# A change to a kernel

A Trainium2 kernel in raw Bass. Each change is traced through the code before it is run; then its result is given, and at the end why.

## The inputs

From the reference program:

~~~python
kernel_name = 'mk_adaln_d1_jaxref_r8_c929d4'
~~~

The reference program's inputs, by name, type and shape:

~~~text
L0_attn_x: float32 [16, 256, 128]
L0_attn_ln1_w: float32 [128]
L0_attn_Wq: float32 [128, 128]
L0_attn_Wk: float32 [128, 128]
L0_attn_Wv: float32 [128, 128]
L0_attn_rel_bias: float32 [32, 16]
L0_attn_scale: float32 [16]
L0_attn_Wo: float32 [128, 128]
L0_attn_ln2_w: float32 [128]
L0_attn_W1: float32 [128, 512]
L0_attn_W2: float32 [512, 128]
L0_ffn_gate_w: float32 [32, 128]
L0_ffn_w1: float32 [32, 128, 96]
L0_ffn_w3: float32 [32, 128, 96]
L0_ffn_w2: float32 [32, 96, 128]
L0_ffn_e_bias: float32 [32]
L0_c: float32 [16, 128]
L0_wmod: float32 [128, 768]
~~~

## The kernel

This version passes the check below. Parts that the changes do not touch are left out, as marked.

~~~python
from contextlib import ExitStack
import numpy as np
import concourse.bass as bass
from concourse import mybir
ALU = mybir.AluOpType
ACT = mybir.ActivationFunctionType
F32 = mybir.dt.float32
BF16 = mybir.dt.bfloat16
I32 = mybir.dt.int32
U32 = mybir.dt.uint32
AX_X = mybir.AxisListType.X
RMAX = bass.bass_isa.ReduceOp.max
P = 128
NB, SEQ, D = 16, 256, 128
TPB = SEQ // P
NT = NB * TPB
H, HD = 16, 8
# ... lines 18 to 22 left out
SAFE = 80.0
RL = 3 * P
UNITS = H // 2
HW = SEQ + P
UW = 2 * HW
# ... lines 28 to 37 left out
S_A, S_B = 0, 2
PRE, CTX = 4, 6
def bucket_one_hot():
    out = np.zeros((NBUCKET, RL), np.float32)
# ... lines 42 to 50 left out
def build(nc, x, ln1_w, Wq, Wk, Wv, rel_bias, scale, Wo, ln2_w, W1, W2, gate_w, w1, w3, w2, e_bias, c, wmod,
          onehot, out):
    ctx = ExitStack()
    with ctx:
        def sb(name, shape, dt=F32):
            return ctx.enter_context(nc.sbuf_tensor(name, shape, dt))
        def sem(name):
            return ctx.enter_context(nc.semaphore(name))
# ... lines 59 to 61 left out
        dist_row = dram("dist_row", (H, RL))
        dist_rep = dram("dist_rep", (H, P, RL))
# ... lines 64 to 82 left out
        scol = sb("scol", [H, 1])
# ... lines 84 to 87 left out
        relb = sb("relb", [NBUCKET, H])
        flagf = sb("flagf", [P, 4])
        flagi = sb("flagi", [1, 4], I32)
# ... lines 91 to 94 left out
        X = sb("X", [P, NT, D])
        Y = sb("Y", [P, NT, D])
        BIAS = sb("BIAS", [P, UNITS, UW])
        w13 = BIAS[:, :, :].rearrange("p u w -> p (u w)")
# ... lines 99 to 115 left out
        head_of = sb("head_of", [P, H])
# ... lines 117 to 121 left out
        V = [sb(f"V{i}", [P, TPB, H, 32]) for i in range(2)]
        NARG = 2 * TPB * H + TPB
        arg = sb("arg", [P, NARG])
        rs = sb("rs", [P, NARG])
        nt1 = sb("nt1", [P, NARG])
        nt2 = sb("nt2", [P, NARG])
        em = sb("em", [P, TPB])
        L = [sb(f"L{i}", [P, UW]) for i in range(2)]
        LM = sb("LM", [P, UW])
        PR = [sb(f"PR{i}", [P, UW]) for i in range(4)]
        YT = sb("YT", [P, H // 4, SEQ])
        rden = sb("rden", [P, TPB, H])
# ... lines 134 to 138 left out
        zt = XH
        hid_flat = [hid[i][:, :, :].rearrange("p c t -> p (c t)") for i in range(2)]
        mrow = hid_flat[1][0:NB, 0:6 * D].rearrange("b (m d) -> b m d", m=6)
# ... lines 142 to 147 stand in the diff
        H2T = [PR[i][:, SEQ:2 * SEQ] for i in range(2)]
        th = [sb(f"th{i}", [P, TPB, NE]) for i in range(2)]
        score = sb("score", [P, TPB, NE])
# ... lines 151 to 181 left out
        xg = [PR[i][:, 0:XG * DW].rearrange("p (j w) -> p j w", w=DW) for i in range(4)]
        xgT = [V[1][:, i, :, :].rearrange("p h s -> p (h s)") for i in range(2)]
        sg = [L[i][:, 0:XG * INNER] for i in range(2)]
# ... lines 185 to 195 left out
        PS = ctx.enter_context(nc.psum_tensor("PS", [P, 8, 512], F32))
        names = """ld_c ld_wm ident_ready ld_x0 ld_x ld_w ld_v ld_b ld_e pool_c pool_s pool_n
            sc_act sc_dve sc_pe md_pe md_dve wr_mod ld_moda0 ld_moda ld_mod gt_pe gt_dve dr_pe dr_dve wr_dist
            rep_dist0 rep_dist1 rep_dist2 rep_dist3 ld_bias0 ld_bias1 ld_bias2 ld_bias3 bias0
# ... lines 200 to 206 stand in the diff
             cnt_pe zero_ready zero_done  x_rows0 x_rows1 x_rows2 x_rows3  tv_pe tv_ready t_ready tw_pe tw_ready
            xt_pe xt_ev gu_pe sg_act a_dve at_pe at_act y_pe y_ev yst0 yst1 settled
             acc_s sum_s acc_ready ost0 ost1 ost2 ost3 ks_pe scat0 scat1 h2_copies""".split()
# ... lines 210 to 212 left out
        def at(b, *batches):
            return isinstance(b, int) and b in batches
        def bank(b, n=512, m=0):
            return PS[:, b, m:m + n]
# ... lines 217 to 229 left out
        def settle(eng):
            eng.sem_inc(s["settled"], 1)
        class Steps:
            def __init__(self, eng, name, start=0, alone=False):
                self.eng, self.sem, self.n, self.at, self.alone = eng, s[name], start, 0, alone
# ... lines 235 to 238 left out
            def wait(self):
                self.eng.wait_ge(self.sem, self.at + self.n)
                if self.alone:
                    settle(self.eng)
# ... lines 243 to 259 left out
        def mean_var(dve, step, n=NT, mean=mean, var=var, tmp=rstd, st1=st1, st2=st2):
            step.wait()
            step(dve.tensor_tensor(st1[:, 0:n], stats[:, 0:n, 1], stats[:, 0:n, 4], ALU.add))
            step(dve.tensor_tensor(st2[:, 0:n], stats[:, 0:n, 1], stats[:, 0:n, 4], ALU.subtract))
# ... lines 264 to 269 left out
        def load_many(engine, table, at, top, n=8):
            return nc.values_load_multi_w_load_instructions(
                table[:, bass.ds(at, n)], engines=[engine], min_val=0, max_val=top,
# ... lines 273 to 282 left out
        def _(sp):
# ... lines 284 to 287 left out
            sp.dma_start(scol[:, :], scale.rearrange("(h a) -> h a", a=1)).then_inc(s["ld_b"], 16)
            sp.dma_start(srep[:, :], scale.rearrange("(h a b) -> h a b", a=1, b=1).to_broadcast([H, HD, 1])
# ... lines 290 to 295 left out
            sp.wait_ge(s["dr_dve"], 2)
            sp.dma_start(dist_row, drow[:, :]).then_inc(s["wr_dist"], 16)
            sp.wait_ge(s["wr_mod"], 16)
            def rows_of_mod(first, n):
                return bass.AP(mod_rows.tensor, first * 6 * D, [[0, P], [6 * D, n], [1, 2 * D]])
            sp.dma_start(moda[:, 0:4, :, :].rearrange("p b m d -> p b (m d)"), rows_of_mod(0, 4)).then_inc(s["ld_moda0"], 16)
            sp.wait_ge(s["wr_dist"], 16)
            def replicate(j):
                sp.dma_start(dist_rep[j::QH, :, :].rearrange("h p l -> p h l"),
                             bass.AP(dist_row.tensor, j * RL, [[0, P], [QH * RL, QH], [1, RL]])
                             ).then_inc(s[f"rep_dist{j}"], 16)
            def skew(j):
                sp.wait_ge(s[f"rep_dist{j}"], 16)
                heads = BIAS[:, 2 * j:2 * j + 2, :].rearrange("p u (i w) -> p (u i) w", w=HW)
                for first, w in ((0, SEQ), (SEQ, P)):
                    src = bass.AP(dist_rep.tensor, j * P * RL + P, [[RL - 1, P], [QH * P * RL, QH], [1, w]])
                    sp.dma_start(heads[:, :, first:first + w], src).then_inc(s[f"ld_bias{j}"], 16)
# ... lines 313 to 322 left out
            for dst, src in (*((wo[g * QH * HD:(g + 1) * QH * HD, :], Wo.rearrange("(c g d) n -> g c d n", c=QH, g=QH)[g])
# ... lines 324 to 326 left out
                             (ebias[:, :], e_bias.rearrange("(a e) -> a e", a=1).to_broadcast([P, NE])),
# ... lines 328 to 330 left out
            sp.dma_start(bass.AP(xs.tensor, 0, [[DW, P], [REGION * DW, NE + 1], [1, DW]]),
                         pad_row[:, :].unsqueeze(1).to_broadcast([P, NE + 1, DW])).then_inc(s["zero_done"], 16)
# ... lines 333 to 335 left out
            sp.wait_ge(s["l_ready"], NB * UNITS + 2)
# ... lines 337 to 347 left out
            first, second = rows_at(0), rows_at(2)
            sp.wait_ge(s["scat0"], 16 * NT * TOPK // 2)
            sp.wait_ge(s["scat1"], 16 * NT * TOPK // 2)
            load_pair(first, 0)
# ... lines 352 to 367 left out
        def _(pool):
# ... lines 369 to 400 left out
            nqk = 2 * TPB * H
            STEPS_N = 15
            def scale_h(b, par):
                pool.wait_ge(s["xh_ready"], b + 1)
                settle(pool)
                pool.tensor_tensor(HB[par][:, :, :], XH[:, :, :], moda[:, bass.ds(b, 1), 1, :].to_broadcast([P, TPB, D]),
                                   ALU.mult).then_inc(s["h_scaled"], 1)
            def shift_h(b, par):
                pool.wait_ge(s["h_scaled"], b + 1)
                settle(pool)
                pool.tensor_tensor(HB[par][:, :, :], HB[par][:, :, :],
                                   moda[:, bass.ds(b, 1), 0, :].to_broadcast([P, TPB, D]), ALU.add).then_inc(s["h_ready"], 1)
            def keep_h(b, par):
                pool.wait_ge(s["h_ready"], b + 1)
                settle(pool)
                pool.tensor_copy(tok(Y, b, 0, TPB), HB[par][:, :, :]).then_inc(s["h_kept"], 1)
            def h_rows(b, par):
                if b >= 2:
                    pool.wait_ge(s["hT_ready"], b - 1)
                    settle(pool)
# ... lines 421 to 423 left out
            def squares(b, par):
                pool.wait_ge(s["raw_done"], b + 1)
                settle(pool)
# ... lines 427 to 429 left out
            def norms(b, hb=None, par=None):
                step = Steps(pool, "pool_n", alone=True)
                step.at = (b - 1) * STEPS_N
                pool.wait_ge(s["ss_ready"], b + 1)
                settle(pool)
                step(pool.tensor_scalar(em[:, :], arg[:, nqk:], KQ_EPS, None, ALU.mult))
                step.wait()
                step(pool.tensor_tensor(arg[:, 0:nqk].rearrange("p (q t h) -> p q t h", q=2, t=TPB),
                                        nt1[:, 0:nqk].rearrange("p (q t h) -> p q t h", q=2, t=TPB),
                                        em[:, :].unsqueeze(1).unsqueeze(3).to_broadcast([P, 2, TPB, H]), ALU.add))
# ... lines 440 to 442 left out
                for i in range(3):
                    step.wait()
                    step(pool.tensor_tensor(nt1[:, :], rs[:, :], rs[:, :], ALU.mult))
# ... lines 446 to 448 left out
                    step(pool.tensor_tensor(nt2[:, :], nt1[:, :], arg[:, :], ALU.mult))
# ... lines 450 to 452 left out
                    step(pool.tensor_scalar(nt1[:, :], nt2[:, :], -0.5, 1.5, ALU.mult, ALU.add))
# ... lines 454 to 456 left out
                    last = step(pool.tensor_tensor(rs[:, :], rs[:, :], nt1[:, :], ALU.mult))
                step.wait()
                pool.sem_inc(s["rs_done"], 1)
                assert step.n == STEPS_N, step.n
            def values(b, par):
                pool.wait_ge(s["rs_done"], b + 1)
                if not at(b, 0):
                    pool.wait_ge(s["pv_done"], (b - 1) * 4 + 2)
                settle(pool)
# ... lines 466 to 470 left out
            def row_max(b, units):
                with pool.If(big == 1):
                    for u in units:
                        pool.wait_ge(s["g_in"], b * UNITS + u + 1)
                        settle(pool)
                        pool.partition_all_reduce(LM[:, :], L[u % 2][:, :], P, RMAX).then_inc(s["g_max"], 1)
            def sequence(b, par, left=NB):
# ... lines 478 to 481 left out
                if left >= 2:
                    squares(b + 2, par)
                    if left >= 4:
                        pool.wait_ge(s["hT_ready"], b + 3)
                        settle(pool)
# ... lines 487 to 489 left out
                row_max(b, range(4, UNITS))
            pool.wait_ge(s["ld_moda0"], 16)
            settle(pool)
# ... lines 493 to 499 left out
            settle(pool)
            norms(1, 3, 1)
            pool.wait_ge(s["flag_ready"], 1)
            big = pool.value_load(flagi[0:1, 0:1], min_val=0, max_val=1)
            pool.wait_ge(s["ld_moda"], 16)
            settle(pool)
# ... lines 506 to 512 left out
            def scatter(g, first=False):
                for j in range(GROUP):
# ... lines 515 to 517 left out
                    settle(pool)
# ... lines 519 to 524 left out
                    if not first or j > 0:
                        pool.wait_ge(s[f"scat{(j + 1) % 2}"], (g * GROUP + j + 1) // 2 * (TPB * TOPK * 16))
                        pool.sem_inc(s["h2_free"], 1)
            pool.wait_ge(s["zero_done"], 16)
            pool.sem_inc(s["h2_free"], GROUP)
            scatter(0, first=True)
            with pool.Fori(1, NB // GROUP) as g:
                scatter(g)
            def y_rows(i, par):
                pool.wait_ge(s["y_ev"], i + 1 + 2)
                settle(pool)
# ... lines 536 to 543 left out
        def _(act):
            xv = x.rearrange("b (t p) d -> p (b t) d", p=P)
            act.dma_start(X[:, 0:8, :], xv[:, 0:8, :]).then_inc(s["ld_x0"], 16)
            act.sem_inc(s["exp_done"], 2)
            act.wait_ge(s["ld_c"], 16)
# ... lines 549 to 554 stand in the diff
                    act.wait_ge(s["qkv_done"], b - 1)
                act.activation(hT[par][:, :], bank(CTX, SEQ), ACT.Copy)
                for t in range(TPB):
                    last = act.activation(hsq[:, t, :], HB[par][:, t, :], ACT.Square, accum_out=ssq[par][:, t:t + 1])
                last.then_inc(s["hT_ready"], 1)
            def raw(b, par):
                act.wait_ge(s["qkv_done"], b + 1)
                act.activation(RAW[par][:, :, :], PS[:, PRE:PRE + TPB, 0:3 * D], ACT.Copy).then_inc(s["raw_done"], 1)
            def qk_heads(b, par):
                act.wait_ge(s["qkt_done"], 2 * b + 1)
                act.activation(KT[par], bank(PRE, SEQ, SEQ), ACT.Copy)
                for j in range(2):
                    last = act.activation(QM[par][:, j, 0:SEQ - 1], bank(PRE, SEQ - 1, 1), ACT.Identity,
# ... lines 568 to 577 stand in the diff
                    act.wait_ge(s["o2_done"], b)
                v = bank(CTX + half).rearrange("p (g t) -> p g t", t=SEQ)
                act.activation(YT[:, 2 * half:2 * half + 2, 1:SEQ], v[:, :, 0:SEQ - 1], ACT.Copy)
                act.activation(YT[:, 2 * half:2 * half + 2, 0:1], v[:, :, SEQ - 1:SEQ], ACT.Copy
                               ).then_inc(s["yt_ready"], 1)
            def yn_T(b):
                act.wait_ge(s["o4_done"], b + 1)
                act.activation(YNT[:, :], bank(CTX + 1, SEQ), ACT.Copy).then_inc(s["ynt_ready"], 1)
            def sequence(b, par, first=False, left=NB):
                exp(b, 0)
                exp(b, 1)
                if not first:
# ... lines 590 to 599 left out
                if not first:
# ... lines 601 to 614 left out
            sequence(0, 0, first=True)
# ... lines 616 to 623 left out
            def stage(b, n):
                act.wait_ge(s["y_ready"], b + 1)
                if not at(b, 0, 1):
# ... lines 627 to 631 left out
            def relu(b, n):
                act.wait_ge(s["m_hid"], b + 1)
                act.activation(hid[n % 2][:, :, :].rearrange("p (a c) t -> p a (c t)", a=2), PS[:, 1:3, :],
                               ACT.Relu).then_inc(s["relu_act"], 1)
            def normal(b, n, k):
                act.wait_ge(s["ln_ready"], k + 1)
                act.wait_ge(s["h2_free"], b + 1)
                for t in range(TPB):
                    c_ = (n % 2) * TPB + t
                    last = act.activation(H2[n][:, t, :], tok1(X, b, t), ACT.Identity, bias=nmr_g[:, c_:c_ + 1],
                                          scale=rstd_g[:, c_:c_ + 1])
                last.then_inc(s["xn_ready"], 1)
            def routed(b, n):
# ... lines 645 to 647 left out
                act.activation(th[n % 2][:, :, :].rearrange("p t e -> p (t e)"), bank(5, TPB * NE),
                               ACT.Tanh, scale=0.5).then_inc(s["r_th"], 1)
                act.activation(ROWS[n][:, :, 1:TOPK, 0:D], H2[n].unsqueeze(2).to_broadcast([P, TPB, TOPK - 1, D]),
# ... lines 651 to 669 left out
            act.wait_ge(s["o2_done"], NB)
# ... lines 671 to 673 left out
            def silu(i, par):
                act.wait_ge(s["gu_pe"], i + 1)
                act.wait_ge(s["a_dve"], i + 1)
                act.activation(sg[par].rearrange("p (a b i) -> p a b i", a=2, b=2),
                               PS[:, 2 + 2 * par:4 + 2 * par, 0:4 * INNER]
                               .rearrange("p a (b g i) -> p a b g i", b=2, g=2)[:, :, :, 0, :],
                               ACT.Silu).then_inc(s["sg_act"], 1)
            def a_T(i, par):
                act.wait_ge(s["at_pe"], i + 1)
                act.wait_ge(s["y_pe"], i + 1)
                act.activation(aT[par][0:INNER, :], PS[0:INNER, 2 + 2 * par, :], ACT.Copy).then_inc(s["at_act"], 1)
            act.sem_inc(s["at_act"], 2)
# ... lines 686 to 702 left out
        def _(pe):
            pe.sem_inc(s["pv_done"], 2)
# ... lines 705 to 709 left out
            pe.matmul(PS[0:NB, 2, :], scT[:, :], wm[:, 0:4 * D], start=True, stop=True)
            pe.matmul(PS[0:NB, 1, 0:2 * D], scT[:, :], wm[:, 4 * D:6 * D], start=True, stop=True).then_inc(s["md_pe"], 1)
            pe.wait_ge(s["ld_b"], 64)
            pe.matmul(PS[0:H, 3, 0:RL], relb[:, :], oneh[:, :], start=True, stop=True).then_inc(s["dr_pe"], 1)
# ... lines 714 to 716 left out
            def h_T(b, par):
                pe.wait_ge(s["h_ready"], b + 1)
                if not at(b, 0):
                    pe.wait_ge(s["hT_ready"], b)
                if not at(b, 0, 1, 2):
                    pe.wait_ge(s["yt_ready"], 2 * (b - 3) + 1)
# ... lines 723 to 725 left out
            def qkv(b, par):
                pe.wait_ge(s["hT_ready"], b + 1)
                if at(b, 1):
                    pe.wait_ge(s["raw_done"], 1)
                elif not at(b, 0):
                    pe.wait_ge(s["qkt_act"], b - 1)
                    pe.wait_ge(s["qkt_dve"], b - 1)
# ... lines 733 to 746 left out
            def pair(b, par, j):
                if j == 0:
# ... lines 749 to 755 stand in the diff
                for quad in range(QH):
                    r = slice(quad * QH * HD, (quad + 1) * QH * HD)
                    last = pe.matmul(bank(S_A + quad, P, SEQ), KT[par][r, P:SEQ], QM[par][r, j, P:SEQ],
                                     start=True, stop=True)
                    if quad == 1:
# ... lines 761 to 767 stand in the diff
                    if not at(b, 0):
                        pe.wait_ge(s["yt_ready"], 2 * b - 1)
                if g == 2 and not at(b, 0):
                    pe.wait_ge(s["y_ready"], b)
                dst = bank(CTX + g // 2, SEQ, (g % 2) * SEQ)
                for j in range(4):
                    h, pr = 4 * g + j, PR[(2 * g + j // 2) % 4]
                    o = dst[32 * j:32 * j + 32, :]
                    pe.matmul(o, V[par][:, 0, h, :], pr[:, (j % 2) * HW:(j % 2) * HW + SEQ],
                              start=True, stop=False, skip_group_check=True)
                for j in range(4):
                    h, pr = 4 * g + j, PR[(2 * g + j // 2) % 4]
                    o = dst[32 * j:32 * j + 32, :]
                    last = pe.matmul(o[:, P:SEQ], V[par][:, 1, h, :], pr[:, (j % 2) * HW + SEQ:(j % 2 + 1) * HW],
                                     start=False, stop=True, skip_group_check=True)
                last.then_inc(s["pv_done"], 1)
            def ctx_T(b, heads=None):
                pe.wait_ge(s["yt_ready"], 2 * b + 2)
                if heads is not None:
                    pe.wait_ge(s["qkt_act"], heads)
                    pe.wait_ge(s["qkt_dve"], heads)
                for t in range(TPB):
                    for g in range(H // 4):
                        last = pe.transpose(bank(PRE + t, P, g * P), YT[:, g, t * P:(t + 1) * P], ident[:, :])
                last.then_inc(s["o2_done"], 1)
            def yn_T(b):
                pe.wait_ge(s["o3_done"], b + 1)
                for t in range(TPB):
                    last = pe.transpose(bank(CTX + 1, P, t * P), YN[:, t, :], ident[:, :])
                last.then_inc(s["o4_done"], 1)
# ... lines 798 to 802 left out
            def sequence(b, par, first=False, left=NB):
                if not first:
# ... lines 805 to 813 left out
                if not first:
                    ctx_T(b - 1, b + 2 if left >= 1 else NB)
                pair(b, par, 3)
                if not first:
# ... lines 818 to 820 left out
                if not first:
# ... lines 822 to 832 left out
            sequence(0, 0, first=True)
# ... lines 834 to 839 left out
                sequence(NB - 1 - left, left % 2 ^ 1, left=left)
            products(NB - 1, 1, 3)
# ... lines 842 to 848 stand in the diff
                for t in range(TPB):
                    last = pe.transpose(bank(0, P, t * P), YS[n % 2][:, t, :], ident[:, :])
# ... lines 851 to 875 left out
            def count(at, left, right, start=False):
                for k in range(TOPK):
                    last = pe.matmul(bank(6, NE, at * NE), left[:, :], right[:, k, :], start=start and k == 0, stop=True,
# ... lines 879 to 883 left out
            def ranks(b, n):
                pe.wait_ge(s["r_mask"], b + 1)
                if not at(b, 0):
                    all_before(n + 1)
                    count(1, rest, OH[(n + 1) % 2][:, 1, :, :])
                count(0, tri, OH[n % 2][:, 0, :, :], start=at(b, 0))
# ... lines 890 to 916 left out
            for j in range(4):
                last = pe.matmul(PS[0:1, 1, j * P:(j + 1) * P], tv[:, j:j + 1], ident[:, :], start=True, stop=True)
            last.then_inc(s["tv_pe"], 1)
            for j in range(2):
                last = pe.matmul(bank(0, P, j * P), skip[:, j:j + 1].to_broadcast([P, P]), ident[:, :], start=True, stop=True)
# ... lines 922 to 932 left out
            def gate_up(i, par, experts):
                pe.wait_ge(s["xt_ev"], i + 1 + 2)
                pe.wait_ge(s["at_act"], i + 1)
                settle(pe)
# ... lines 937 to 941 left out
            def a_T(i, par):
                pe.wait_ge(s["a_dve"], i + 1 + 2)
                for j in range(XG):
                    last = pe.transpose(PS[0:INNER, 2 + 2 * par, j * P:(j + 1) * P], aa[par][:, j * INNER:(j + 1) * INNER],
                                        ident[:, :])
                last.then_inc(s["at_pe"], 1)
            def down(i, par, experts):
                pe.wait_ge(s["at_act"], i + 1 + 2)
                pe.wait_ge(s["y_ev"], i + 1)
                settle(pe)
# ... lines 952 to 955 left out
            pe.sem_inc(s["y_pe"], 2)
            def experts(i, n):
                return load_many(mybir.EngineType.PE, e_of, i * XG, NE - 1, n * XG)
            def eight_steps(i, turn, now=None, ahead=None, left=XSTEPS):
                first = now is not None
                if first:
# ... lines 962 to 966 left out
                for n in range(8):
# ... lines 968 to 973 left out
                    if not first or n > 0:
# ... lines 975 to 978 left out
            begin, ahead = experts(0, 1), experts(1, 1)
            rows_T(0, 0, 0)
            rows_T(1, 1, 0)
            gate_up(0, 0, begin)
            eight_steps(0, 0, begin, ahead)
# ... lines 984 to 990 left out
            for b in range(NB):
                if summed_on_pe(b):
# ... lines 993 to 999 left out
                    if b + len(G) < NB:
                        pe.wait_ge(s["ks_pe"], n + 1)
                        pe.sem_inc(s[f"g_free{r}"], 1)
                    n += 1
        @block.vector
        def _(dve):
            st = Steps(dve, "dve_s")
            dve.sem_inc(s["l_ready"], 2)
            dve.sem_inc(s["z_done"], 1)
            dve.sem_inc(s["xt_ev"], 2)
            dve.sem_inc(s["a_dve"], 2)
            dve.sem_inc(s["y_ev"], 2)
            def layer_stats(first, n):
                for i in range(first, first + n):
                    last = dve.bn_stats(stats[:, i, :], X[:, i, :])
                st(last)
            def layer_roots(first, n):
                r = slice(first, first + n)
                st.wait()
                st(dve.tensor_tensor(st1[:, r], stats[:, r, 1], stats[:, r, 4], ALU.add))
                st(dve.tensor_tensor(st2[:, r], stats[:, r, 1], stats[:, r, 4], ALU.subtract))
# ... lines 1021 to 1031 left out
            nqk = 2 * TPB * H
            def x_hat(b):
                if not at(b, 0):
                    dve.wait_ge(s["h_scaled"], b)
                for t in range(TPB):
                    last = dve.tensor_scalar(XH[:, t, :], tok1(X, b, t), mean[:, bass.ds(b * TPB + t, 1)],
                                              rstd[:, bass.ds(b * TPB + t, 1)], ALU.subtract, ALU.mult)
                last.then_inc(s["xh_ready"], 1)
            def sums(b, par):
                dve.wait_ge(s["sq_done"], b + 1)
                dve.tensor_reduce(nt1[:, 0:nqk], sq[:, :].rearrange("p (n d) -> p n d", d=HD), AX_X, ALU.add)
                dve.tensor_scalar(arg[:, nqk:], ssq[par][:, :], 1.0 / D, RMS_EPS, ALU.mult, ALU.add
                                  ).then_inc(s["ss_ready"], 1)
            def normalize_qk(b, par):
                dve.wait_ge(s["rs_done"], b + 1)
                for t in range(TPB):
                    last = dve.tensor_tensor(
                        QKN[:, :].rearrange("p (q t h d) -> p q t h d", q=2, t=TPB, h=H)[:, :, t, :, :],
                        RAW[par][:, t, 0:2 * D].rearrange("p (q h d) -> p q h d", q=2, h=H),
                        rs[:, 0:nqk].rearrange("p (q t h) -> p q t h", q=2, t=TPB)[:, :, t, :].unsqueeze(3)
                        .to_broadcast([P, 2, H, HD]), ALU.mult)
                last.then_inc(s["qn_done"], 1)
            def q_heads(b, par):
                dve.wait_ge(s["qkt_done"], 2 * b + 2)
                dve.tensor_tensor(QM[par][:, 2:QH, 0:SEQ - 1],
# ... lines 1057 to 1081 stand in the diff
                dve.reciprocal(rden[:, :, :], v[:, :, :, HD]).then_inc(s["c_s"], 1)
                dve.wait_ge(s["c_s"], b + 1)
                dve.tensor_tensor(YN[:, :, :].rearrange("p t (h d) -> p t h d", d=HD), v[:, :, :, 0:HD],
                                  rden[:, :, :].unsqueeze(3).to_broadcast([P, TPB, H, HD]), ALU.mult).then_inc(s["o3_done"], 1)
            def y_rows(b):
# ... lines 1087 to 1091 left out
                for t in range(TPB):
                    last = dve.bn_stats(stats[:, bass.ds(b * TPB + t, 1), :].rearrange("p a s -> p (a s)"), tok1(Y, b, t))
                if at(b, NB - 1):
# ... lines 1095 to 1129 stand in the diff
                    y_rows(b - 1)
            dve.memset(drow[:, 0:P], MASKED).then_inc(s["dr_dve"], 1)
            dve.wait_ge(s["sc_act"], 1)
# ... lines 1133 to 1140 left out
            dve.tensor_copy(mrow[:, 0:4, :].rearrange("b m d -> b (m d)"), PS[0:NB, 2, :])
            st(dve.tensor_copy(mrow[:, 4:6, :].rearrange("b m d -> b (m d)"), PS[0:NB, 1, 0:2 * D]))
# ... lines 1143 to 1148 left out
            st(dve.tensor_scalar(gg, gg, 0.0, 2.0, ALU.is_ge, ALU.mult))
            st(dve.tensor_scalar(cc, cc, 1.0, None, ALU.add))
            st.wait()
# ... lines 1152 to 1158 stand in the diff
            dve.wait_ge(s["gt_pe"], 1)
            dve.tensor_scalar(wqkv[:, :], wqkv[:, :], ln1[:, 0:1], None, ALU.mult)
            dve.tensor_copy(gateT[:, :], bank(4, NE)).then_inc(s["gt_dve"], 1)
            dve.wait_ge(s["ident_ready"], 1)
            st(dve.tensor_reduce(head_of[:, :], ident[:, :].rearrange("p (h d) -> p h d", h=H), AX_X, ALU.add))
            st.wait()
            st(dve.tensor_reduce(hmask[:, :], head_of[:, :].rearrange("p (c j) -> p j c", j=QH), AX_X, ALU.add))
            st.wait()
            st(dve.tensor_scalar(hmask[:, :], hmask[:, :], srep[:, 0:1], None, ALU.mult))
# ... lines 1168 to 1190 stand in the diff
            sums(0, 0)
            dve.wait_ge(s["ss_ready"], 1)
            st(dve.tensor_scalar(em[:, :], arg[:, nqk:], KQ_EPS, None, ALU.mult))
            st.wait()
            st(dve.tensor_tensor(arg[:, 0:nqk].rearrange("p (q t h) -> p q t h", q=2, t=TPB),
                                 nt1[:, 0:nqk].rearrange("p (q t h) -> p q t h", q=2, t=TPB),
                                 em[:, :].unsqueeze(1).unsqueeze(3).to_broadcast([P, 2, TPB, H]), ALU.add))
            st.wait()
            rsqrt(dve, st, rs[:, :], arg[:, :], nt1[:, :], nt2[:, :])
            st.wait()
            dve.sem_inc(s["rs_done"], 1)
# ... lines 1202 to 1207 left out
            dve.wait_ge(s["flag_ready"], 1)
            big = dve.value_load(flagi[0:1, 0:1], min_val=0, max_val=1)
            sequence(0, 0, first=True)
            dve.wait_ge(s["ld_v"], 16 * 9)
            dve.tensor_scalar(w1s[:, :], w1s[:, :], ln2[:, 0:1], None, ALU.mult).then_inc(s["w1_scaled"], 1)
            with dve.Fori(0, 5) as two:
                b = two * 2 + 1
                sequence(b, 1)
# ... lines 1216 to 1221 stand in the diff
            mean_var(dve, st)
            st.wait()
            st(dve.tensor_tensor(st1[:, :], mean[:, :], mean[:, :], ALU.mult))
# ... lines 1225 to 1231 left out
            def mlp_out(b, n, j):
                step = Steps(dve, "m_s")
                step.at = b * STEPS_M
# ... lines 1235 to 1240 left out
                step(dve.tensor_tensor(zt[:, :, :], zt[:, :, :], modb[:, bass.ds(b, 1), 0, :].to_broadcast([P, TPB, D]),
# ... lines 1242 to 1245 left out
                settle(dve)
# ... lines 1247 to 1250 left out
            def group_stats(g, n):
                step = Steps(dve, "rg_s")
                step.at = g * STEPS_G
# ... lines 1254 to 1262 left out
            def modulated(b, n):
                step = Steps(dve, "h_s")
                step.at = b
                dve.wait_ge(s["xn_ready"], b + 1)
                step(dve.tensor_tensor(H2[n], H2[n], modb[:, bass.ds(b, 1), 2, :].to_broadcast([P, TPB, D]), ALU.mult))
                step.wait()
                dve.tensor_tensor(H2[n], H2[n], modb[:, bass.ds(b, 1), 1, :].to_broadcast([P, TPB, D]),
                                  ALU.add).then_inc(s["h2_ready"], 1)
            ids = nt1[:, 0:TPB * TOPK]
            oht = OHT[:, :, :, :].rearrange("p t k e -> p (t k) e")
            def pick(b, j):
                step = Steps(dve, "rt_s")
                step.at = b * STEPS_R
# ... lines 1276 to 1278 left out
                step(dve.tensor_tensor(sel[:, :, :], score[:, :, :], ebias[:, :].unsqueeze(1).to_broadcast([P, TPB, NE]), ALU.add))
                step.wait()
                settle(dve)
# ... lines 1282 to 1285 left out
                settle(dve)
# ... lines 1287 to 1292 left out
                dve.tensor_tensor(OH[j % 2][:, :, :, :].rearrange("p t k e -> p (t k) e"),
                                  iota_e[:, :].unsqueeze(1).to_broadcast([P, TPB * TOPK, NE]),
                                  ids.unsqueeze(2).to_broadcast([P, TPB * TOPK, NE]), ALU.is_equal
                                  ).then_inc(s["r_mask"], 1)
                dve.wait_ge(s["r_mask"], b + 1)
                step(dve.tensor_tensor(OHT[:, :, :, :], OH[j % 2][:, :, :, :],
                                       score[:, :, :].unsqueeze(2).to_broadcast([P, TPB, TOPK, NE]), ALU.mult))
                step.wait()
                step(dve.tensor_reduce(rk[:, :], oht, AX_X, ALU.add))
                step.wait()
                step(dve.tensor_reduce(wsum[:, :], rk[:, :].rearrange("p (t k) -> p t k", t=TPB), AX_X, ALU.add))
# ... lines 1304 to 1306 left out
                dve.tensor_tensor(ROWS[j][:, :, :, D],
                                  rk[:, :].rearrange("p (t k) -> p t k", t=TPB),
                                  wsum[:, :].unsqueeze(2).to_broadcast([P, TPB, TOPK]), ALU.mult)
                assert step.n == STEPS_R - 2, step.n
            def place(b, j):
                step = Steps(dve, "rt_s", start=STEPS_R - 2)
                step.at = b * STEPS_R
                dve.wait_ge(s["r_rank"], b + 1)
                step(dve.tensor_tensor(OHT[:, :, :, :], OH[j % 2][:, :, :, :],
                                       bank(6, TPB * NE).rearrange("p (t e) -> p t e", t=TPB).unsqueeze(2)
                                       .to_broadcast([P, TPB, TOPK, NE]), ALU.mult))
                step.wait()
                step(dve.tensor_reduce(rk[:, :], oht, AX_X, ALU.add))
# ... lines 1320 to 1354 left out
            for j in range(2):
                last = dve.tensor_scalar(ge[:, j, :], tend[:, :], tile_no[:, j:j + 1], None, ALU.is_le)
            st(last)
            st.wait()
            st(dve.tensor_tensor(ge2[:, :, :], ge[:, :, :], ntile[:, :].unsqueeze(1).to_broadcast([P, 2, NE]), ALU.mult))
            st(dve.tensor_reduce(tv[:, 0:2], ge[:, :, :], AX_X, ALU.add))
            st.wait()
            st(dve.tensor_reduce(tv[:, 2:4], ge2[:, :, :], AX_X, ALU.add))
            st(dve.tensor_scalar(nt1[:, 0:2], tv[:, 0:2], NE - 0.5, float(P), ALU.is_lt, ALU.mult))
# ... lines 1364 to 1368 left out
            st(dve.tensor_tensor(nt2[:, 0:2], tile_no[:, :], tv[:, 2:4], ALU.subtract))
            st(dve.tensor_reduce(rk[:, 0:2], last_at[:, :, :], AX_X, ALU.add))
            st.wait()
            st(dve.tensor_tensor(wsum[:, :], nt2[:, 0:2], nt1[:, 0:2], ALU.mult))
            st.wait()
            st(dve.tensor_tensor(nt2[:, 0:2], wsum[:, :], rk[:, 0:2], ALU.min))
            st.wait()
            dve.tensor_tensor(skip[:, :], wsum[:, :], nt2[:, 0:2], ALU.subtract)
            st(dve.scalar_tensor_tensor(tv[:, 2:4], tv[:, 0:2], float(REGION), nt2[:, 0:2], ALU.mult, ALU.add))
# ... lines 1378 to 1380 left out
            dve.tensor_copy(treg[:, :, :].rearrange("p a b -> p (a b)"), PS[0:1, 1, :]).then_inc(s["t_ready"], 1)
# ... lines 1382 to 1386 left out
            def rows_ev(i, par, buf, first=False):
                dve.wait_ge(s["xt_pe"], i + 1)
                if not first:
# ... lines 1390 to 1393 left out
            def act_mul(i, par):
                dve.wait_ge(s["sg_act"], i + 1)
                dve.tensor_tensor(aa[par].rearrange("p (a b i) -> p a b i", a=2, b=2),
                                  sg[par].rearrange("p (a b i) -> p a b i", a=2, b=2),
                                  PS[:, 2 + 2 * par:4 + 2 * par, 0:4 * INNER]
                                  .rearrange("p a (b g i) -> p a b g i", b=2, g=2)[:, :, :, 1, :],
                                  ALU.mult).then_inc(s["a_dve"], 1)
            def y_evac(i, par, buf, turns=None):
# ... lines 1402 to 1404 left out
                dve.tensor_tensor(yo[par].rearrange("p (j d) -> p j d", j=XG),
                                  bank(6 + par).rearrange("p (j d) -> p j d", j=XG),
                                  tag[buf][:, :, 0:1].to_broadcast([P, XG, D]), ALU.mult)
                dve.tensor_tensor(yidx[par][:, :], tag[buf][:, :, 1], twice[:, bass.ds(i * XG, XG)], ALU.max
                                  ).then_inc(s["y_ev"], 1)
            def step(i, n, turns, left=XSTEPS):
                if left >= 1:
                    act_mul(i + 1, (n + 1) % 2)
                if left >= 2:
                    rows_ev(i + 2, n % 2, (n + 2) % 4, first=at(i, 0, 1))
                if not at(i, 0):
                    y_evac(i - 1, (n + 1) % 2, (n + 3) % 4, None if at(i, 1, 2) else turns)
# ... lines 1417 to 1429 left out
            for b in range(NB):
                r, o = b % len(G), acc[b % 4]
                if summed_on_pe(b):
                    dve.wait_ge(s["ks_pe"], n + 1)
                    dve.tensor_tensor(o, bank(n % 4, SEQ).rearrange("p (t d) -> p t d", t=TPB),
                                      modb[:, b:b + 1, 3, :].to_broadcast([P, TPB, D]), ALU.mult).then_inc(s["acc_s"], 1)
                    n += 1
                    dve.wait_ge(s["acc_s"], n)
                else:
# ... lines 1439 to 1444 left out
                    if b + len(G) < NB:
                        dve.sem_inc(s[f"g_free{r}"], 1)
                    dve.tensor_tensor(o, o, modb[:, b:b + 1, 3, :].to_broadcast([P, TPB, D]), ALU.mult).then_inc(s["sum_s"], 1)
# ... lines 1448 to 1470 left out
~~~

## The check

Each version is built for the chip and then run in the instruction-level simulator with its race detector on. The run must end, and the outputs must be finite and agree with the reference within bounds. A version can fail by a data race, a semaphore race, a deadlock, NaN or inf, wrong values, a read of memory that it has not written, or a refusal by the build. The simulator fills memory that was never written with NaN and refuses most reads of bytes that still belong to an earlier tile.

## Change 1, to the kernel above

~~~diff
--- before.py
+++ after.py
@@ -142,6 +142,7 @@
         mtmp = hid_flat[1][0:NB, 6 * D:8 * D].rearrange("b (m d) -> b m d", m=2)
         oneh = hid_flat[0][0:NBUCKET, 0:RL]
         drow = hid_flat[0][0:H, RL:2 * RL]
+        dex = sb("dex", [H, RL])[:, :]
         h2_flat = [QKT[:, i * TPB * TOPK * DW:(i + 1) * TPB * TOPK * DW] for i in range(GROUP)]
         ROWS = [f.rearrange("p (t k w) -> p t k w", t=TPB, k=TOPK) for f in h2_flat]
         H2 = [r[:, :, 0, 0:D] for r in ROWS]
@@ -200,7 +201,7 @@
             dve_s flag_ready hm_ready
             xh_ready h_scaled h_ready h_kept xt_done hT_ready qkv_done raw_done sq_done ss_ready rs_done v_ready
             qn_done qkt_done
-            qkt_act qkt_dve qk_done l_ready g_max g_in g_dve exp_done pv_done yt_ready o2_done o3_done o4_done
+            qkt_act qkt_dve qk_done l_ready g_max g_in g_dve g_ok dr_ex fl_ready exp_done pv_done yt_ready o2_done o3_done o4_done
             ynt_ready o5_done y_ready
             c_s ys_staged m_t m_tev m_hid relu_act w1_scaled m_z z_done
             m_s h_s rt_s rg_s h2_free h2_ready r_t r_tev r_lg r_th r_mask r_rank ln_ready xn_ready  pos_ready
@@ -549,6 +550,8 @@
             act.activation(cth[:, :], csb[:, :], ACT.Tanh, scale=0.5).then_inc(s["sc_act"], 1)
             for i in range(1, 4):
                 act.dma_start(X[:, i * 8:(i + 1) * 8, :], xv[:, i * 8:(i + 1) * 8, :]).then_inc(s["ld_x"], 16)
+            act.wait_ge(s["fl_ready"], 1)
+            act.activation(dex, drow[:, :], ACT.Exp, scale=flagf[0:H, 2:3]).then_inc(s["dr_ex"], 1)
             def make_hT(b, par):
                 act.wait_ge(s["xt_done"], b + 1)
                 if not at(b, 0, 1):
@@ -568,10 +571,12 @@
                                           scale=hmask[:, j:j + 1])
                 last.then_inc(s["qkt_act"], 1)
             def exp(b, u):
-                act.wait_ge(s["l_ready"], b * UNITS + u + 1 + 2)
-                if u % 2 == 0:
-                    act.wait_ge(s["pv_done"], b * 4 + u // 2 + 1)
-                act.activation(PR[u % 4][:, :], L[u % 2][:, :], ACT.Exp).then_inc(s["exp_done"], 1)
+                act.wait_ge(s["qk_done"], b * UNITS + u + 1)
+                act.wait_ge(s["g_ok"], b * UNITS + u + 1)
+                act.wait_ge(s["l_ready"], b * UNITS + u + 1)
+                first = S_A if u % 2 == 0 else S_B
+                act.activation(L[u % 2][:, :].rearrange("p (j w) -> p j w", j=2), PS[:, first:first + 2, 0:HW], ACT.Exp
+                               ).then_inc(s["exp_done"], 1)
             def context(b, half):
                 act.wait_ge(s["pv_done"], b * 4 + 2 * half + 2 + 2)
                 if half == 0 and not at(b, 0):
@@ -749,7 +754,7 @@
                     pe.wait_ge(s["qkt_act"], b + 1)
                 if j == 2:
                     pe.wait_ge(s["qkt_dve"], b + 1)
-                pe.wait_ge(s["l_ready"], b * UNITS + 2 * j + 2)
+                pe.wait_ge(s["exp_done"], b * UNITS + 2 * j + 2)
                 for quad in range(QH):
                     r = slice(quad * QH * HD, (quad + 1) * QH * HD)
                     pe.matmul(bank(S_A + quad, SEQ), KT[par][r, 0:P], QM[par][r, j, :], start=True, stop=True)
@@ -761,7 +766,7 @@
                         last.then_inc(s["qk_done"], 1)
                 last.then_inc(s["qk_done"], 1)
             def products(b, par, g, h_done=None):
-                pe.wait_ge(s["exp_done"], b * UNITS + 2 * g + 2 + 2)
+                pe.wait_ge(s["l_ready"], b * UNITS + 2 * g + 2 + 2)
                 if g == 0:
                     pe.wait_ge(s["v_ready"], b + 1)
                     pe.wait_ge(s["hT_ready"], h_done)
@@ -842,7 +847,7 @@
             ctx_T(NB - 1)
             yn_T(NB - 1)
             y_out(NB - 1)
-            pe.wait_ge(s["l_ready"], NB * UNITS + 2)
+            pe.wait_ge(s["exp_done"], NB * UNITS + 2)
             pe.wait_ge(s["w1_scaled"], 1)
             def m_transposes(b, n):
                 pe.wait_ge(s["ys_staged"], b + 1)
@@ -1057,25 +1062,38 @@
                                   bank(PRE + 1, SEQ - 1, 1).unsqueeze(1).to_broadcast([P, QH - 2, SEQ - 1]),
                                   hmask[:, 2:QH].unsqueeze(2).to_broadcast([P, QH - 2, SEQ - 1]), ALU.mult
                                   ).then_inc(s["qkt_dve"], 1)
-            def add(b, u):
-                dve.wait_ge(s["qk_done"], b * UNITS + u + 1)
-                dve.wait_ge(s["exp_done"], b * UNITS + u + 1)
+            def unit(b, u, begin=False, end=False):
+                before, v = (b, u - 1) if u else (b - 1, UNITS - 1), (u - 1) % UNITS
+                if not begin:
+                    dve.wait_ge(s["exp_done"], before[0] * UNITS + v + 1 + 2)
+                    if v % 2 == 0:
+                        dve.wait_ge(s["pv_done"], before[0] * 4 + v // 2 + 1)
+                if not end:
+                    at = S_A if u % 2 == 0 else S_B
+                    scores = PS[:, at:at + 2, 0:HW]
+                    lv = L[u % 2][:, :].rearrange("p (j w) -> p j w", j=2)
                 settle(dve)
-                at = S_A if u % 2 == 0 else S_B
-                def plus_bias():
-                    return dve.tensor_tensor(L[u % 2][:, :].rearrange("p (j w) -> p j w", j=2), PS[:, at:at + 2, 0:HW],
-                                             BIAS[:, u, :].rearrange("p (j w) -> p j w", j=2), ALU.add)
                 with dve.If(big == 1):
-                    plus_bias().then_inc(s["g_in"], 1)
-                    dve.wait_ge(s["g_max"], b * UNITS + u + 1)
-                    m = LM[:, :].rearrange("p (j w) -> p j w", j=2)
-                    v = L[u % 2][:, :].rearrange("p (j w) -> p j w", j=2)
-                    dve.tensor_tensor(m[:, :, P:SEQ], m[:, :, P:SEQ], m[:, :, SEQ:], ALU.max).then_inc(s["g_dve"], 1)
-                    dve.wait_ge(s["g_dve"], b * UNITS + u + 1)
-                    dve.tensor_tensor(v[:, :, 0:SEQ], v[:, :, 0:SEQ], m[:, :, 0:SEQ], ALU.subtract)
-                    dve.tensor_tensor(v[:, :, SEQ:], v[:, :, SEQ:], m[:, :, P:SEQ], ALU.subtract).then_inc(s["l_ready"], 1)
+                    if not begin:
+                        dve.tensor_copy(PR[v % 4][:, :], L[v % 2][:, :]).then_inc(s["l_ready"], 1)
+                    if not end:
+                        dve.wait_ge(s["qk_done"], b * UNITS + u + 1)
+                        settle(dve)
+                        dve.tensor_tensor(lv, scores, BIAS[:, u, :].rearrange("p (j w) -> p j w", j=2), ALU.add
+                                          ).then_inc(s["g_in"], 1)
+                        dve.wait_ge(s["g_max"], b * UNITS + u + 1)
+                        m = LM[:, :].rearrange("p (j w) -> p j w", j=2)
+                        dve.tensor_tensor(m[:, :, P:SEQ], m[:, :, P:SEQ], m[:, :, SEQ:], ALU.max).then_inc(s["g_dve"], 1)
+                        dve.wait_ge(s["g_dve"], b * UNITS + u + 1)
+                        dve.tensor_tensor(scores[:, :, 0:SEQ], lv[:, :, 0:SEQ], m[:, :, 0:SEQ], ALU.subtract)
+                        dve.tensor_tensor(scores[:, :, SEQ:], lv[:, :, SEQ:], m[:, :, P:SEQ], ALU.subtract
+                                          ).then_inc(s["g_ok"], 1)
                 with dve.Else():
-                    plus_bias().then_inc(s["l_ready"], 1)
+                    if begin:
+                        dve.sem_inc(s["g_ok"], NB * UNITS)
+                    else:
+                        dve.tensor_tensor(PR[v % 4][:, :], L[v % 2][:, :], BIAS[:, v, :], ALU.mult
+                                          ).then_inc(s["l_ready"], 1)
             def normalize(b):
                 dve.wait_ge(s["o2_done"], b + 1)
                 v = PS[:, PRE:PRE + TPB, :].rearrange("p t (h s) -> p t h s", s=32)
@@ -1095,35 +1113,35 @@
                     st(last)
             def zero_bias(j):
                 dve.wait_ge(s[f"ld_bias{j}"], 32)
-                dve.memset(BIAS[:, 2 * j:2 * j + 2, :].rearrange("p u (i w) -> p u i w", w=P)[:, :, 1:6:3, P - 1], 0.0)
-                dve.memset(BIAS[:, 2 * j:2 * j + 2, :].rearrange("p u (i w) -> p u i w", w=P)[:, :, 2:6:3, P - 1], 0.0
+                dve.memset(BIAS[:, 2 * j:2 * j + 2, :].rearrange("p u (i w) -> p u i w", w=P)[:, :, 1:6:3, P - 1], 1.0)
+                dve.memset(BIAS[:, 2 * j:2 * j + 2, :].rearrange("p u (i w) -> p u i w", w=P)[:, :, 2:6:3, P - 1], 1.0
                            ).then_inc(s["bias0"], 1)
                 dve.wait_ge(s["bias0"], j + 1)
             def sequence(b, par, first=False, left=NB):
                 if first:
                     zero_bias(0)
-                add(b, 0)
-                add(b, 1)
+                unit(b, 0, begin=first)
+                unit(b, 1)
                 if left >= 1:
                     normalize_qk(b + 1, 1 - par)
                 if first:
                     zero_bias(1)
-                add(b, 2)
-                add(b, 3)
+                unit(b, 2)
+                unit(b, 3)
                 if left >= 2:
                     sums(b + 2, par)
                 if left >= 1:
                     q_heads(b + 1, 1 - par)
                 if first:
                     zero_bias(2)
-                add(b, 4)
-                add(b, 5)
+                unit(b, 4)
+                unit(b, 5)
                 if not first:
                     normalize(b - 1)
                 if first:
                     zero_bias(3)
-                add(b, 6)
-                add(b, 7)
+                unit(b, 6)
+                unit(b, 7)
                 if left >= 5:
                     x_hat(b + 5)
                 if not first:
@@ -1152,7 +1170,29 @@
             dve.scalar_tensor_tensor(gg, gg, -1.0, mtmp[:, :, :], ALU.add, ALU.mult).then_inc(s["md_dve"], 1)
             dve.wait_ge(s["dr_pe"], 1)
             dve.wait_ge(s["ld_b"], 64)
-            dve.tensor_scalar(drow[:, P:], PS[0:H, 3, P:RL], scol[:, 0:1], None, ALU.mult).then_inc(s["dr_dve"], 1)
+            st(dve.tensor_scalar(drow[:, P:], PS[0:H, 3, P:RL], scol[:, 0:1], None, ALU.mult))
+            st(dve.scalar_tensor_tensor(flagf[0:H, 1:2], scol[:, :], -1.0, scol[:, :], ALU.mult, ALU.max))
+            st(dve.memset(nt1[0:32, 0:32], 0.0))
+            st.wait()
+            st(dve.tensor_reduce(flagf[0:H, 0:1], drow[:, P:], AX_X, ALU.max, apply_absolute_value=True))
+            st.wait()
+            st(dve.tensor_tensor(nt1[0:H, 0:32], flagf[0:H, 0:1].to_broadcast([H, 32]),
+                                 flagf[0:H, 1:2].to_broadcast([H, 32]), ALU.add))
+            st.wait()
+            st(dve.transpose(nt2[0:32, 0:32], nt1[0:32, 0:32]))
+            st.wait()
+            st(dve.tensor_reduce(flagf[0:32, 3:4], nt2[0:32, 0:32], AX_X, ALU.max))
+            st.wait()
+            st(dve.tensor_scalar(flagf[0:32, 2:3], flagf[0:32, 3:4], SAFE, None, ALU.is_le))
+            st.wait()
+            dve.sem_inc(s["fl_ready"], 1)
+            st(dve.tensor_scalar(flagf[0:32, 3:4], flagf[0:32, 2:3], -1.0, 1.0, ALU.mult, ALU.add))
+            st.wait()
+            dve.tensor_copy(flagi[0:1, 0:1], flagf[0:1, 3:4]).then_inc(s["flag_ready"], 1)
+            st(dve.tensor_scalar(drow[:, :], drow[:, :], flagf[0:H, 3:4], None, ALU.mult))
+            st.wait()
+            dve.wait_ge(s["dr_ex"], 1)
+            dve.scalar_tensor_tensor(drow[:, :], dex, flagf[0:H, 2:3], drow[:, :], ALU.mult, ALU.add).then_inc(s["dr_dve"], 1)
             layer_roots(0, 8)
             x_hat(0)
             dve.wait_ge(s["ld_w"], 16 * 5)
@@ -1168,23 +1208,6 @@
             st.wait()
             dve.sem_inc(s["hm_ready"], 1)
             x_hat(1)
-            dve.wait_ge(s["dr_dve"], 2)
-            st(dve.tensor_reduce(flagf[0:H, 0:1], drow[:, P:], AX_X, ALU.max, apply_absolute_value=True))
-            st(dve.scalar_tensor_tensor(flagf[0:H, 1:2], scol[:, :], -1.0, scol[:, :], ALU.mult, ALU.max))
-            st.wait()
-            st(dve.tensor_tensor(flagf[0:H, 2:3], flagf[0:H, 0:1], flagf[0:H, 1:2], ALU.add))
-            st.wait()
-            st(dve.memset(nt1[0:32, 0:32], 0.0))
-            st.wait()
-            st(dve.tensor_copy(nt1[0:H, 0:1], flagf[0:H, 2:3]))
-            st.wait()
-            st(dve.transpose(nt2[0:32, 0:32], nt1[0:32, 0:32]))
-            st.wait()
-            st(dve.tensor_reduce(flagf[0:1, 3:4], nt2[0:1, 0:32], AX_X, ALU.max))
-            st.wait()
-            st(dve.tensor_scalar(flagf[0:1, 3:4], flagf[0:1, 3:4], SAFE, -1.0, ALU.is_le, ALU.mult))
-            st.wait()
-            dve.tensor_scalar(flagi[0:1, 0:1], flagf[0:1, 3:4], 1.0, None, ALU.add).then_inc(s["flag_ready"], 1)
             x_hat(2)
             dve.wait_ge(s["ld_x"], 48)
             layer_stats(8, NT - 8)
@@ -1216,6 +1239,7 @@
                 sequence(b + 1, 0)
             for left in range(4, -1, -1):
                 sequence(NB - 1 - left, left % 2 ^ 1, left=left)
+            unit(NB, 0, end=True)
             normalize(NB - 1)
             y_rows(NB - 1)
             dve.wait_ge(s["y_ready"], NB)
~~~

### Trace

1. The hunks in order.
 - New SBUF tensor `dex` [16, 384] F32, 1536 bytes per partition.
 - New semaphores `g_ok`, `dr_ex`, `fl_ready`.
 - ACT prologue: wait `fl_ready`, then Exp from `drow` to `dex`, scale `flagf[0:H, 2:3]`.
 - ACT `exp`: PSUM score banks to `L[u % 2]`, with waits on `qk_done`, `g_ok`, `l_ready`.
 - PE `pair`: wait moved to `exp_done`.
 - PE `products`: wait moved to `l_ready`.
 - PE before the MLP: wait moved to `exp_done`.
 - DVE `add` becomes `unit`: the product L*BIAS into `PR`, one unit late; a big branch keeps the maximum.
 - `zero_bias` writes 1.0; `sequence` calls `unit`.
 - DVE prologue: flag computation moved before the dist row, `drow` rewritten; the old block is removed.
 - DVE tail: `unit(NB, 0, end=True)`.

2. `dex` is a separate allocation and small; the full SBUF total cannot be formed from the printed lines. `drow` is `hid_flat[0][0:H, RL:2 * RL]`, columns 384 to 767 of partitions 0 to 15. `oneh` has columns 0 to 383 of the same buffer, so the new DVE writes do not touch the one-hot table.

3. ACT prologue, who writes its inputs? `drow[:, 0:P]` comes from the memset carrying `dr_dve`, `drow[:, P:]` from the `st(dve.tensor_scalar(...))`. Both precede an `st.wait()` on DVE, and `dve.sem_inc(s["fl_ready"], 1)` follows that. The scale `flagf[0:32, 2:3]` is also complete by the `st.wait()` directly before the increment. So each input is written before ACT reads it.

4. Is the flag right on all 16 rows? `nt1[0:32, 0:32]` is zeroed and then, after a wait, rows 0 to 15 are filled with their own sum over 32 columns. The 32x32 transpose puts sum p in column p of each row. The max over X gives one value on 32 partitions. `is_le` SAFE gives 1 for small, and 1 minus it gives big. `nt1` has 2*2*16+2 = 66 columns, so 32 fit. `flagi` receives 0 or 1, matching `min_val=0, max_val=1`. The `flagf` column 3 rewrite after `fl_ready` is not in the ACT operand, which is column 2. This closes.

5. Does anything change `drow` while ACT reads it? ACT:
 `act.wait_ge(s["fl_ready"], 1)`
 `act.activation(dex, drow[:, :], ACT.Exp, scale=flagf[0:H, 2:3]).then_inc(s["dr_ex"], 1)`
 The read covers columns 0 to 383 of `drow` on 16 partitions, and its completion is `dr_ex` = 1.
 DVE after `fl_ready`:
 `st(dve.tensor_scalar(flagf[0:32, 3:4], ...))`, `st.wait()`, `tensor_copy(flagi...)`,
 `st(dve.tensor_scalar(drow[:, :], drow[:, :], flagf[0:H, 3:4], None, ALU.mult))`,
 `st.wait()`, and only then `dve.wait_ge(s["dr_ex"], 1)`.
 The in-place multiplication writes the same 16 x 384 words. Its only wait beforehand is `st.wait()`, which counts `dve_s`, incremented by DVE's own steps. Nothing between `fl_ready` and this write depends on ACT finishing.

6. Could another order exist between them? From ACT to DVE the only edge printed in this region is `dr_ex`, and it stands after the write. From DVE to ACT, `fl_ready` is incremented before the write, so ACT need not see the write finished either. The earlier `sc_act` wait precedes the whole block and belongs to the Tanh, before the Exp. The Trainium skill's overview says engines run in parallel and synchronize only through semaphores, and that unsynced access to one memory is a real hazard. The read and the write are therefore unordered in both directions, on every input, since this code is outside the `If`.

7. The numerical effect depends on timing. With flag 0 for big, the multiplier is 0, so a write that wins gives `dex` = exp(0) = 1 for all distances, masked ones included. If ACT wins, `dex` is exp(bias), and the final `dex * flag + drow` gives the intended row. The last `scalar_tensor_tensor` is ordered after `dr_ex` and after `st.wait()`, so it is itself clean.

8. Does the chain reach this point without a deadlock? ACT posts `sc_act` and issues its three X loads before waiting for `fl_ready`. DVE needs `dr_pe` and `ld_b`, produced by the PE matmul and SP loads; the printed lines show neither needing ACT's Exp. DVE then reaches `fl_ready`. No cycle shows in the printed lines.

9. Counts in the loop, with k = 8b+u. `exp` writes `L[u % 2]`, last read by product k-2. `l_ready` starts at 2, and after product k-2 equals k+1, which is the wait. `unit` waits for `exp_done` of k+3 for product k, which is start 2 plus k+1 exps. For k=0 this is 3; for k=127 it is 130. PE's next pair at 8b+2j+2 requires exp 8b+2j-1 complete, so both bank pairs are free. `products` waits for 8b+2g+4, that is products through 2g+1. These match.

10. `PR[v % 4]` reuse: for even v the wait is `4b + v//2 + 1`. With `pv_done` starting at 2, group 4b+v/2-2 has been consumed. For k=4 the wait is 3, which is group 0 done; it frees slots 0 and 1. The tail `unit(NB, 0, end=True)` has before = (15, 7) and v = 7, waits 130, and writes `PR[3]`, giving `l_ready` 130 = `NB * UNITS + 2`. The local `at` inside `unit` hides the helper but is not called there.

11. The `g_ok` gate: in the small case `begin` adds 128, meeting each wait up to 128. In the big case each unit adds one after both score halves are written back, so ACT reads PSUM afterwards. PE writes those banks again only after `exp_done`. `products` and `pair` order inside `sequence` is partly left out, so the big branch's full schedule is not traced. The 1.0 fills match a multiplicative bias on the small path.

12. Weighing: the loop counts close. The unordered pair is the ACT Exp read of `drow` against the DVE in-place multiplication before `wait_ge(s["dr_ex"], 1)`. It lies in the prologue, before any attention unit, and holds on every schedule. The race detector is expected to report it before output values are compared.

Verdict before the run: it fails with a data race (chance of passing: 4 in 100).

### Result

The version failed with a data race.

~~~text
RaceCondition: Single-core race (core 0)
WRITE(hid0) without proper synchronization with prior op READ(hid0) which is Activation instruction #6, but this WRITE is only synchronized with Activation instructions through #2.
Prior Instruction I-1704 : ACT Activation wait:S[fl_ready]>=1 out=[dt.float32@dex_set:[[384, 16], [1, 384]]] in=[dt.float32@hid0_set+384:[[1024, 16], [1, 384]], 0, dt.float32@flagf_set+2:[[4, 16], [1, 1]], 0] func=ActivationFunctionType.Exp  update:S[dr_ex]++1
Current Instruction I-6459 : DVE TensorScalarPtr out=[dt.float32@hid0_set+384:[[1024, 16], [1, 384]]] in=[dt.float32@hid0_set+384:[[1024, 16], [1, 384]], dt.float32@flagf_set+3:[[4, 16], [1, 1]]] op0=AluOpType.mult reverse0=False op1=AluOpType.bypass reverse1=False apply_transpose=False is_tensor_scalar_addr=False is_scalar_tensor_tensor=False is_tensor_tensor_scan=False negate_second_output=False  update:S[dve_s]++1
~~~

## Trying a fix

Steps 5 and 6 already found this. The message's READ(hid0) is the `ACT.Exp` I-1704 over `drow`, which raises `dr_ex`; its WRITE(hid0) is I-6459, the in-place multiply by `flagf[0:H, 3:4]`. That write is covered only through Activation #2, the read is #6. The wait on `dr_ex` has to precede the write.

~~~diff
--- before.py
+++ after.py
@@ -1190,7 +1190,7 @@
             st.wait()
             dve.tensor_copy(flagi[0:1, 0:1], flagf[0:1, 3:4]).then_inc(s["flag_ready"], 1)
+            dve.wait_ge(s["dr_ex"], 1)
             st(dve.tensor_scalar(drow[:, :], drow[:, :], flagf[0:H, 3:4], None, ALU.mult))
             st.wait()
-            dve.wait_ge(s["dr_ex"], 1)
             dve.scalar_tensor_tensor(drow[:, :], dex, flagf[0:H, 2:3], drow[:, :], ALU.mult, ALU.add).then_inc(s["dr_dve"], 1)
             layer_roots(0, 8)
~~~

The multiply now starts after the Exp has completed, and `st.wait()` still separates it from the final combine, which also follows `dr_ex`. ACT needs only `fl_ready`, raised earlier, so the moved wait adds no cycle, and no count or space changes. The printed loop counts close. The remaining risk is a second fault hidden behind this one, in the attention schedule, whose lines are partly left out, or in its reuse of buffers. Chance of passing: 77 in 100.

The patched version passed the check.

The pass confirms that the write only had to wait for the Exp. It does not show which branch of the `If` ran, and the patched version was not run on a chip. The patch cures the fault: the edge now stands before the first DVE write that needs it. It gives up the overlap of the multiply with the Exp and keeps the whole change.

## Why change 1 failed

The rule comes from the code and the message: a write must be ordered after another engine's earlier read of the same bytes, and a semaphore that only the writing engine raises cannot by itself give that order. Before the change ACT did not read `drow` in the printed lines: DVE finished it, and SP read it after `dr_dve` reached 2.

A chip is exposed too: the Trainium skill's overview calls unsynced access to one memory by parallel engines a real hazard. In the small-bias case the multiplier is 0, so elements overwritten before ACT reads them give exp(0) = 1, even where masked. How often that would happen is not run.

The trace in hindsight. The verdict before the run was right, and by the reported cause. Steps 5 and 6 decided it. These counts hold when recounted: `exp_done` 3 to 130, `l_ready` ending at 130, 66 columns in `nt1`, `PR[3]` at the tail. Step 3 holds: "Both precede an `st.wait()`" is true, and though the memset of `drow[:, 0:P]` increments `dr_dve`, which that wait does not count, it is earlier DVE compute than the steps that the wait counts, so the wait covers it. The patched version keeps that memset and its pass raised no objection. That pass also settles, for the simulator and the tested input, the doubts of steps 2, 8 and 11 on space, deadlock and left-out order; whether the test took the big branch is not shown. The second fault that the forecast of the fix allowed for did not appear.

To carry over. When an engine is handed a buffer by a semaphore and the signalling engine then updates that buffer in place, check that the wait for the reader's completion stands before the first such write, not only before the use of the reader's result.
